# A change to a kernel

A Trainium2 kernel in raw Bass. Each change is traced through the code before it is run; then its result is given, and at the end why.

## The inputs

From the reference program:

~~~python
kernel_name = 'mk_decoder_postln_d1_seqx_r4_24ba00'
~~~

The reference program's inputs, by name, type and shape:

~~~text
x: float32 [8, 256, 256]
ctx_1024: float32 [8, 256, 256]
L0_attn_W_kv: float32 [256, 64]
L0_attn_g_kv: float32 [64]
L0_attn_W_kdec: float32 [64, 256]
L0_attn_W_vdec: float32 [64, 256]
L0_attn_W_q: float32 [256, 128]
L0_attn_W_qdec: float32 [128, 256]
L0_attn_W_krope: float32 [256, 512]
L0_attn_W_qrope: float32 [128, 512]
L0_attn_W_o: float32 [256, 256]
L0_xattn_W: float32 [256, 256]
L0_xattn_b: float32 [256]
L0_ffn_Wg: float32 [256, 8]
L0_ffn_bg: float32 [8]
L0_ffn_W1: float32 [8, 256, 1024]
L0_ffn_b1: float32 [8, 1024]
L0_ffn_W2: float32 [8, 1024, 256]
L0_ffn_b2: float32 [8, 256]
~~~

## The kernel

This version passes the check below. Parts that the changes do not touch are left out, as marked.

~~~python
import concourse.bass as bass
from concourse import mybir
from contextlib import ExitStack
F32 = mybir.dt.float32
F16 = mybir.dt.float16
BF16 = mybir.dt.bfloat16
I32 = mybir.dt.int32
ACT = mybir.ActivationFunctionType
ALU = mybir.AluOpType
AX = mybir.AxisListType
P = 128
B, T, D = 8, 256, 256
TT = T // P
DC = D // P
H = 16
HD = D // H
RD = 32
QK = 64
KVR, QR = 64, 128
E, F = 8, 1024
EW = 2 * D * F // P
# ... lines 22 to 28 stand in the diff
N_TILES = (2 * TOK + E * (P - 1)) // P
ROWS = TOK + P
W_SCALE = 64.0
RMS_EPS, LN_EPS = 1e-6, 1e-5
SELF_SCALE = float(HD + RD) ** -0.5
CROSS_SCALE = float(HD) ** -0.5
C_COS = 0
# ... lines 36 to 44 left out
C_LANE = C_TILE + N_TILES
C_TOK1 = C_LANE + P
C_DUMMY = C_TOK1 + NT
C_ALL = C_DUMMY + 1
BEHIND = {"x_transpose": 0, "latents": 0, "latents_scale": 0, "kv_transpose": 0, "values": 0, "qk": 0, "rot": 0,
# ... lines 50 to 60 stand in the diff
    6: [("cross_scale", 0), ("cross_max", 2), ("cross_max", 3)],
# ... lines 62 to 92 stand in the diff
        return sum(u in names for u, _ in listed)
    here = i if isinstance(i, int) else None
    inside = units(here)
    n = count(inside[:inside.index(unit)])
    if here is not None:
        return (sum(count(units(j)) for j in range(i)) + n) // per
    steady = count(STEP)
    return i * (steady // per) + (sum(count(units(j)) for j in range(LOOP0)) + n - LOOP0 * steady) // per
def decoder_layer(nc, x, ctx_in, w_kv, g_kv, w_q, wq_heads, wk_content, wk_rope, wv, wo, wx,
                  xb, wg, bg, w_exp, b1t, b2, table, out, x2_rows, acc_rows):
    stack = ExitStack()
    with stack:
        def sb(name, shape, dt=F32):
            return stack.enter_context(nc.sbuf_tensor(name, shape, dt))
        def sem(name):
            return stack.enter_context(nc.semaphore(name))
        tab = sb("tab", [P, C_ALL])
# ... lines 110 to 121 left out
        wph = sb("wph", [P, W_ALL], F16)
        wpl = sb("wpl", [P, W_ALL], F16)
        wo_sb = sb("wo_sb", [P, DC, D])
        wx_sb = sb("wx_sb", [P, DC, D])
        wg_sb = sb("wg_sb", [P, DC, E])
        g_sb = sb("g_sb", [KVR, 1])
# ... lines 128 to 137 stand in the diff
        xTh = xT[:, 0:T].bitcast(F16).rearrange("p (c t) -> p c t", c=DC)
        xTl = xT[:, T:2 * T].bitcast(F16).rearrange("p (c t) -> p c t", c=DC)
        qch, qcl = sb("qch", [P, T], F16), sb("qcl", [P, T], F16)
        kvn = sb("kvn", [P, TT, KVR])
        kvh, kvl = sb("kvh", [KVR, T], F16), sb("kvl", [KVR, T], F16)
        v_sb = lo_tail[:, 2048:3072].rearrange("p (t h d) -> p t h d", t=TT, h=H)
# ... lines 144 to 146 left out
        qk = hi_tail[:, 0:4096].rearrange("p (g a t) -> p g a t", g=H // 2, a=2)
# ... lines 148 to 158 left out
        probs = sb("probs", [P, 4, 2 * T])
        oP = sb("oP", [P, 4, T])
        rec = sb("rec", [P, TT, H])
        o_tok = sb("o_tok", [P, TT, D])
        oT = sb("oT", [P, DC, T])
# ... lines 164 to 170 stand in the diff
        x2 = sb("x2", [P, TT, D])
        x2T = sb("x2T", [P, DC, T])
        swap = [sb(f"swap{i}", [P, 2, T]) for i in range(2)] + [x2T]
        logits = sb("logits", [P, NT, E])
        wstage0 = sb("wstage0", [P, PIECE])
# ... lines 176 to 188 left out
        tile_e = sb("tile_e", [P, N_TILES], I32)
        wstage = [wstage0[:, :], wpl[:, 0:2 * PIECE].bitcast(F32)]
# ... lines 191 to 193 left out
        idx_s = [sb(f"idx_s{i}", [P, 1], I32) for i in range(2)]
        xparts = xT[:, :].bitcast(F16).rearrange("p (u k c t) -> p u k c t", u=2, k=2, c=DC)
        xh = [xparts[:, i, 0, :, :] for i in range(2)]
        xl = [xparts[:, i, 1, :, :] for i in range(2)]
        act = probs[:, :, :].rearrange("p a n -> p (a n)").rearrange("p (u f t) -> p u f t", u=2, f=FC)
# ... lines 199 to 205 stand in the diff
        W_RAW = [(W_KV, W_KR), (W_KR, W_KC), (W_KC, W_ALL)]
        wraw = hi_tail[:, 0:W_ALL]
        bank = [stack.enter_context(nc.psum_tensor(f"bank{i}", [P, 512], F32)) for i in range(8)]
        ps_s, ps_t, ps_o, ps_m = bank[0:2], bank[2:4], bank[4:6], bank[6:8]
        ps_qk = ps_s + ps_t + ps_s + ps_t
        ps_sh = [ps_s[i][:, :].bitcast(F16) for i in range(2)]
# ... lines 212 to 215 left out
        w_ld = [sem(f"wstage_loaded{i}") for i in range(2)]
        w_hi, w_lo = sem("w_high_done"), sem("w_low_done")
        pe_xT, a_xT, v_xT = sem("pe_x_transposed"), sem("xT_high"), sem("xT_low")
        pe_qkv, a_qc, v_qc = sem("pe_latents"), sem("qc_high"), sem("qc_low")
        a_ss, v_kvn = sem("kv_squares"), sem("kv_normed")
# ... lines 221 to 228 stand in the diff
        pe_t, a_p = sem("pe_scoresT"), sem("probs_ready")
        pe_pv, a_o = sem("pe_pv"), sem("pv_copied")
        pe_n1 = [sem(f"pe_out_by_token{i}") for i in range(2)]
        v_n1 = [sem(f"out_normed{i}") for i in range(2)]
# ... lines 233 to 239 left out
        v_x2, x2_st = sem("x2_ready"), sem("x2_stored")
# ... lines 241 to 251 left out
        pe_h, a_g = sem("pe_hidden"), sem("hidden_act")
        v_ah, v_al = sem("hidden_high"), sem("hidden_low")
        pe_y, v_yt, v_y = sem("pe_expert_out"), sem("expert_biased"), sem("expert_weighted")
# ... lines 255 to 257 left out
        def raw(at, n, rows=P):
# ... lines 259 to 274 left out
        LATE = (E - EARLY) * PIECES
        x_rows = x.rearrange("b (t p) d -> p (b t) d", p=P)
        c_rows = ctx_in.rearrange("b (t p) d -> p (b t) d", p=P)
        w_pieces = w_exp.rearrange("n p f -> p n f")
# ... lines 279 to 289 stand in the diff
            with engine.Fori(LOOP0, LOOP1) as i:
                step(i, None)
            for i in range(LOOP1, LAST_STEP):
                step(i, i)
        block = stack.enter_context(nc.Block())
        @block.sync
        def _(sp):
            sp.dma_start(x_sb[:, :, :], x_rows[:, 0:TT, :]).then_inc(x_ld, 16)
            sp.dma_start(loads[0][0], loads[0][1]).then_inc(c_ld, 16)
            for dst, src in raw_loads:
                sp.dma_start(dst, src).then_inc(r_ld, 16)
            for dst, src in loads[1:]:
                sp.dma_start(dst, src).then_inc(c_ld, 16)
            sp.wait_ge(c_ms, 1)
            sp.dma_start(x2_rows[TOK:ROWS, :], oP[:, 0, :]).then_inc(x2_st, 16)
            sp.dma_start(acc_rows[TOK:ROWS, :], oP[:, 0, :]).then_inc(x2_st, 16)
            sp.wait_ge(x2_st, 32)
            def step(i, i0):
                if i0 is None or 1 <= i0 < B:
                    sp.wait_ge(pe_xT, i)
                    sp.dma_start(x_sb[:, :, :], x_rows[:, bass.ds(i * TT, TT), :]).then_inc(x_ld, 16)
                if i0 is None or 1 <= i0 <= B:
                    c = i - 1
# ... lines 313 to 322 stand in the diff
            each_step(sp, step)
            sp.wait_ge(x2_st, 32 * (B + 1))
            sp.dma_start(b2_sb, b2.rearrange("e d -> (e d)").partition_broadcast(P)).then_inc(b2_ld, 16)
            for j in range(LATE):
                sp.wait_ge(w_lo, EARLY * PIECES + 1 + max(j - 1, 0))
                sp.dma_start(wstage[j % 2].unsqueeze(1), w_pieces[:, EARLY * PIECES + j:EARLY * PIECES + j + 1, :]).then_inc(w_ld[j % 2], 16)
            sp.wait_ge(sc_st, 16 * N_TILES)
            for k in range(4):
                sp.dma_start(fin[:, 4 * k:4 * k + 4, :], acc_st_rows[:, 4 * k:4 * k + 4, :]).then_inc(f_ld[k], 16)
            for k in range(4):
                sp.wait_ge(v_f, k + 1)
                sp.dma_start(out_rows[:, 4 * k:4 * k + 4, :], fin[:, 4 * k:4 * k + 4, :]).then_inc(f_st, 16)
            sp.wait_ge(f_st, 64)
        @block.gpsimd
        def _(pool):
# ... lines 338 to 346 left out
            def inverse_root(value):
                roots["n"] += 1
                pool.wait_ge(v_var, roots["base"] + roots["n"])
                nc.gpsimd.tensor_tensor(value, value, minus_half[:, 0:value.shape[1]], ALU.pow).then_inc(p_rs, 1)
            def step(i, i0):
                if i0 is None:
                    start, roots["base"], roots["n"] = roots["n"], i * 3 + (roots["n"] - 3 * LOOP0), 0
                for u, k in units(i0):
# ... lines 355 to 368 stand in the diff
                        pool.wait_ge(v_x1, b + 1)
                        pool.wait_ge(a_x1h, b + 1)
                        nc.gpsimd.tensor_tensor(
                            x1s[:, :, :, HD:2 * HD].rearrange("p t h d -> p (t h) d"),
                            x1[:, :, :].rearrange("p t (h d) -> p (t h) d", d=HD),
                            x1s[:, :, :, 0:HD].rearrange("p t h d -> p (t h) d"), ALU.subtract).then_inc(p_x1l, 1)
                    elif u == "context":
                        pool.wait_ge(a_ch, b + 1)
                        nc.gpsimd.tensor_tensor(
                            cs[:, :, :, 2 * HD:3 * HD].rearrange("p t h d -> p (t h) d"),
                            ctx_raw[:, :, :].rearrange("p t (h d) -> p (t h) d", d=HD),
                            cs[:, :, :, 0:HD].rearrange("p t h d -> p (t h) d"), ALU.subtract).then_inc(p_cl, 1)
                    elif u == "keep":
                        if i0 is None or before("cross_out", i, (u, k)):
                            pool.wait_ge(v_r[1], i - 2)
                        nc.gpsimd.tensor_tensor(x1_prev[:, :, :], x1[:, :, :], xb_sb[:, :].unsqueeze(1).broadcast_to([P, TT, D]),
                                                ALU.add).then_inc(p_prev, 1)
# ... lines 386 to 390 left out
            def gather(n, u, gate):
                if gate is not None:
                    pool.wait_ge(pe_ft, gate)
                first = gate is None
                nc.gpsimd.tensor_copy(idx_g[u][:, :], slot_row[:, bass.ds(n, 1)]).then_inc(p_ix0 if first else p_ix, 1)
                pool.wait_ge(x2_st, 32 * (B + 1))
                pool.wait_ge(p_ix0 if first else p_ix, n + 1 if first else gate)
                nc.gpsimd.indirect_dma_start(
                    out=xg[u], out_offset=None, in_=x2_rows[:, :],
                    in_offset=bass.IndirectOffsetOnAxis(ap=idx_g[u][:, 0:1], axis=0)).then_inc(g_ld[u], 16)
            def scatter(n, u, after):
                pool.wait_ge(v_y, n + 1)
                if after is not None:
                    pool.wait_ge(sc_st, after)
                nc.gpsimd.tensor_copy(idx_s[u][:, :], slot_row[:, bass.ds(n, 1)]).then_inc(p_ixs, 1)
                pool.wait_ge(x2_st, 32 * (B + 1))
                pool.wait_ge(p_ixs, n + 1)
                nc.gpsimd.indirect_dma_start(
                    out=acc_rows[:, :], out_offset=bass.IndirectOffsetOnAxis(ap=idx_s[u][:, 0:1], axis=0),
                    in_=yb[u], in_offset=None, compute_op=ALU.add).then_inc(sc_st, 16)
# ... lines 411 to 422 left out
            pool.wait_ge(sc_st, 16 * N_TILES)
# ... lines 424 to 426 left out
        def _(act_e):
            act_e.wait_ge(r_ld, 16 * N_RAW)
            for at, end in W_RAW:
                rows = KVR if at == W_KC else P
                nc.scalar.activation(wph[0:rows, at:end], wraw[0:rows, at:end], ACT.Copy, scale=W_SCALE).then_inc(pw_hi, 1)
# ... lines 432 to 446 stand in the diff
                        act_e.wait_ge(pe_xT, b + 1)
                        nc.scalar.activation(xTh.rearrange("p c t -> p (c t)"), ps_m[0][:, :], ACT.Copy).then_inc(a_xT, 1)
                    elif u == "latents":
                        act_e.wait_ge(pe_qkv, b + 1)
                        for t in range(TT):
                            if t:
                                act_e.wait_ge(a_ss, b * TT + t)
                            nc.scalar.activation(sq[:, :], ps_m[0][:, t * KVR:(t + 1) * KVR], ACT.Square, scale=1.0 / W_SCALE,
                                                 accum_out=ss[:, t:t + 1]).then_inc(a_ss, 1)
                        nc.scalar.activation(qch[:, :], ps_m[1][:, 0:T], ACT.Copy, scale=1.0 / W_SCALE).then_inc(a_qc, 1)
                    elif u == "values":
# ... lines 458 to 470 stand in the diff
                        nc.scalar.activation(part(x1s, 2), by_head(x1[:, :, :]), ACT.Copy)
                        nc.scalar.activation(part(x1s, 0), by_head(x1[:, :, :]), ACT.Copy).then_inc(a_x1h, 1)
                    elif u == "context":
                        act_e.wait_ge(ctx_ld, b * 16 + 16)
                        nc.scalar.activation(part(cs, 1), by_head(ctx_raw[:, :, :]), ACT.Copy)
                        nc.scalar.activation(part(cs, 0), by_head(ctx_raw[:, :, :]), ACT.Copy).then_inc(a_ch, 1)
                    elif u == "values_in":
                        if i0 is None or before("cross_pv", i, (u, k)):
                            act_e.wait_ge(pe_pv, before(PV, i, (u, k)))
                        nc.scalar.activation(part(c_sb, 0), by_head(ctx_raw[:, :, :]), ACT.Copy).then_inc(a_cv, 1)
                    elif u in ("cross_exp", "self_exp"):
                        cross = u == "cross_exp"
                        at = before(EXP, i, (u, k))
                        act_e.wait_ge(pe_t, at + 1)
                        if k % 4 == 0 and (i0 is None or at):
                            act_e.wait_ge(pe_pv, before(EXP, i, (u, k), per=4))
# ... lines 487 to 494 stand in the diff
                        n_other = before(("self_norm", "cross_norm")[other], i, (u, k))
                        if k == 0 and (i0 is None or n_other):
                            act_e.wait_ge(pe_n1[other], n_other)
                        nc.scalar.activation(oP[:, k, :], ps_o[k % 2][:, 0:T], ACT.Copy).then_inc(a_o, 1)
                    elif u == "stack_transpose":
                        act_e.wait_ge(pe_xc, b * 4 + k + 1)
                        nc.scalar.activation(xc[:, 2 * k:2 * k + 2, :, :].rearrange("p g a t -> p (g a t)"), ps_sh[k % 2],
                                             ACT.Copy).then_inc(a_xc, 1)
                    elif u in ("self_back", "cross_back"):
                        a = 0 if u == "self_back" else 1
                        act_e.wait_ge(pe_n2[a], b + 1)
                        nc.scalar.activation(oT[:, :, :].rearrange("p c t -> p (c t)"), ps_m[0][:, :], ACT.Copy).then_inc(a_n2[a], 1)
                    elif u == "x2_transpose":
                        act_e.wait_ge(pe_x2T, b + 1)
                        nc.scalar.activation(x2T[:, :, :].rearrange("p c t -> p (c t)"), ps_m[0][:, :], ACT.Copy).then_inc(a_x2T, 1)
                        act_e.wait_ge(v_x2, b + 1)
                        rows = bass.ds(b * TT, TT)
                        act_e.dma_start(x2_st_rows[:, rows, :], x2[:, :, :]).then_inc(x2_st, 16)
                        act_e.dma_start(acc_st_rows[:, rows, :], x2[:, :, :]).then_inc(x2_st, 16)
            each_step(act_e, step)
# ... lines 515 to 521 stand in the diff
                nc.scalar.activation(xh[u].rearrange("p c t -> p (c t)"), bank[u][:, 0:D], ACT.Copy).then_inc(a_xh, 1)
            def hidden(n, u, e, half):
                act_e.wait_ge(pe_h, n * 2 + half + 1)
                for f in range(4 * half, 4 * half + 4):
                    last = nc.scalar.activation(
                        act[:, u, f, :], bank[2 + 2 * u + half][:, (f % 4) * P:(f % 4 + 1) * P], ACT.Gelu,
                        bias=b1_sb[:, bass.ds(e * FC + f, 1)], scale=1.0 / W_SCALE)
                last.then_inc(a_g, 1)
            def tile(n, u, split, following=True):
                e = act_e.value_load(tile_e[0:1, bass.ds(n, 1)], min_val=0, max_val=E - 1)
                if split is not None:
                    act_e.wait_ge(v_al, split)
                hidden(n, u, e, 0)
                if following:
                    slots_high(n + 1, 1 - u)
                hidden(n, u, e, 1)
# ... lines 538 to 548 left out
        def _(dve):
            chain = {"n": 0, "base": 0}
            roots = {"n": 0, "base": 0}
            def link(ins, plain=False):
                chain["n"] += 1
                ins.then_inc(v_ch, 1)
                dve.wait_ge(v_ch, chain["base"] + chain["n"])
# ... lines 556 to 560 left out
            def root_ready():
                dve.wait_ge(p_rs, roots["base"] + roots["n"])
# ... lines 563 to 567 left out
            nc.vector.memset(mx2[:, :], 0.0).then_inc(w_lo, 1)
# ... lines 569 to 573 left out
            nc.vector.tensor_copy(mask_b[:, :], tab[:, C_MASK:C_MASK + P])
            nc.vector.tensor_copy(maskt_b[:, :], tab[:, C_MASKT:C_MASKT + P])
            nc.vector.tensor_copy(up_b[:, :], tab[:, C_UP:C_UP + P]).then_inc(c_bf, 1)
            for n, (at, end) in enumerate(W_RAW):
                dve.wait_ge(pw_hi, n + 1)
                rows = KVR if at == W_KC else P
# ... lines 580 to 590 stand in the diff
                link(last, plain=True)
                for t in range(TT):
                    last = nc.vector.bn_aggr(mv[:, t, :], stats[:, t, :])
                link(last)
                inverse_root(nc.vector.tensor_scalar(rstd[:, :], mv[:, :, 1], LN_EPS, None, ALU.add))
            def layer_norm_scale(a, done):
# ... lines 597 to 600 left out
                last.then_inc(done, 1)
# ... lines 602 to 614 left out
                nc.vector.tensor_copy(mT[a][:, :], ps_m[0][:, 0:T // 2].bitcast(BF16)).then_inc(v_mT[a], 1)
            VCH, VROOT = 7, 3
            def step(i, i0):
                if i0 is None:
# ... lines 619 to 625 stand in the diff
                        dve.wait_ge(a_xT, b + 1)
                        nc.vector.tensor_tensor(xTl.rearrange("p c t -> p (c t)"), ps_m[0][:, :],
                                                xTh.rearrange("p c t -> p (c t)"), ALU.subtract).then_inc(v_xT, 1)
                    elif u == "latents":
                        dve.wait_ge(a_ss, b * TT + TT)
                        inverse_root(nc.vector.tensor_scalar(rs[:, :], ss[:, :], 1.0 / KVR, RMS_EPS, ALU.mult, ALU.add))
                    elif u == "latents_scale":
# ... lines 633 to 638 left out
                        nc.vector.scalar_tensor_tensor(qcl[:, :], ps_m[1][:, 0:T], 1.0 / W_SCALE, qch[:, :], ALU.mult,
                                                       ALU.subtract).then_inc(v_qc, 1)
                    elif u == "kv_transpose":
                        dve.wait_ge(pe_kvT, b + 1)
                        nc.vector.tensor_scalar(kvh[:, :], ps_m[0][0:KVR, 0:T], g_sb[:, 0:1], None, ALU.mult).then_inc(v_kvh, 1)
                        dve.wait_ge(v_kvh, b + 1)
                        nc.vector.scalar_tensor_tensor(kvl[:, :], ps_m[0][0:KVR, 0:T], g_sb[:, 0:1], kvh[:, :], ALU.mult,
# ... lines 646 to 673 stand in the diff
                        nc.vector.tensor_scalar(nm[:, 0], mx[:, :, 0].rearrange("p (n a) -> p a n", a=2), -1.0, None, ALU.mult)
                        link(nc.vector.tensor_tensor(mx2[:, :], mx[:, :, 1], mx[:, :, 2], ALU.max))
                        nc.vector.tensor_scalar(nm[:, 1], mx2[:, :].rearrange("p (n a) -> p a n", a=2), -1.0, None,
                                                ALU.mult).then_inc(v_nm[0], 1)
# ... lines 678 to 682 left out
                    elif u == "self_out":
# ... lines 684 to 687 left out
                        nc.vector.tensor_tensor(x1[:, :, :].rearrange("p t d -> p (t d)"), ps_m[1][:, :],
                                                x_res[:, :, :].rearrange("p t d -> p (t d)"), ALU.add).then_inc(v_r[0], 1)
# ... lines 690 to 693 left out
                    elif u == "cross_max":
                        dve.wait_ge(s_full, before(FULL, i, (u, k)) + 1)
                        nc.vector.tensor_reduce(mxc[:, k, :], ps_s[k % 2][:, :].rearrange("p (a k) -> p a k", a=2),
                                                axis=AX.X, op=ALU.max).then_inc(s_used, 1)
                    elif u == "cross_maxT":
                        dve.wait_ge(s_used, before(MAX, i, (u, k)))
# ... lines 700 to 705 left out
                    elif u == "cross_out":
                        dve.wait_ge(pe_w[1], b + 1)
                        dve.wait_ge(x2_st, b * 32 + 32)
                        dve.wait_ge(p_prev, b + 1)
                        nc.vector.tensor_tensor(x2[:, :, :].rearrange("p t d -> p (t d)"), ps_m[1][:, :],
                                                x1_prev[:, :, :].rearrange("p t d -> p (t d)"), ALU.add).then_inc(v_r[1], 1)
# ... lines 712 to 715 left out
                    elif u == "logits":
                        dve.wait_ge(pe_lg, b + 1)
                        nc.vector.tensor_tensor(logits[:, bass.ds(b * TT, TT), :],
                                                ps_m[1][:, 0:TT * E].rearrange("p (t e) -> p t e", e=E),
                                                bg_sb[:, :].unsqueeze(1).broadcast_to([P, TT, E]), ALU.add).then_inc(v_lg, 1)
# ... lines 721 to 744 left out
            first, second = rt[4], rt[5]
# ... lines 746 to 773 left out
            nc.vector.tensor_scalar(tile_e[:, :], slot_t[0][:, :], float(E - 1), None, ALU.min).then_inc(v_te, 1)
# ... lines 775 to 793 left out
            for s, (k, t) in enumerate(steps):
# ... lines 795 to 799 left out
                nc.vector.tensor_scalar(oh_tile[s % 2][:, N_TILES:], tab[:, C_TILE:C_TILE + N_TILES], tilenos[k][:, t:t + 1],
                                        weight[k][:, t:t + 1], ALU.is_equal, ALU.mult).then_inc(v_oh, 1)
# ... lines 802 to 807 left out
            nc.vector.tensor_scalar(slot_row[:, :], slot_t[2][:, :], -1.0, None, ALU.add).then_inc(v_rows, 1)
            dve.wait_ge(v_rows, 1)
            def low_slots(n, u):
                dve.wait_ge(a_xh, n + 1)
                nc.vector.tensor_tensor(xl[u].rearrange("p c t -> p (c t)"), bank[u][:, 0:D],
                                        xh[u].rearrange("p c t -> p (c t)"), ALU.subtract).then_inc(v_xl, 1)
            def split_hidden(n, u, half):
                dve.wait_ge(a_g, n * 2 + half + 1)
                at = slice(4 * half, 4 * half + 4)
                nc.vector.tensor_copy(ah[:, u, at, :], act[:, u, at, :]).then_inc(v_ah, 1)
                dve.wait_ge(v_ah, n * 2 + half + 1)
                nc.vector.tensor_tensor(al[:, u, at, :], act[:, u, at, :], ah[:, u, at, :], ALU.subtract).then_inc(v_al, 1)
            def weigh(n, u, after):
                e = dve.value_load(tile_e[0:1, bass.ds(n, 1)], min_val=0, max_val=E - 1)
                dve.wait_ge(pe_y, n + 1)
                if after is not None:
# ... lines 824 to 830 stand in the diff
                if following:
# ... lines 832 to 838 stand in the diff
            tile(0, 0, False)
            tile(1, 1)
            weigh(0, 0, None)
            tile(2, 0)
            weigh(1, 1, None)
            with dve.Fori(0, (N_TILES - 5) // 2) as j:
# ... lines 845 to 852 left out
            for k in range(4):
                dve.wait_ge(f_ld[k], 16)
                at = slice(4 * k, 4 * k + 4)
# ... lines 856 to 868 left out
        def _(pe):
            mm = nc.tensor.matmul
# ... lines 871 to 908 left out
            def project_heads(a, w):
                for t in range(TT):
                    for c in range(DC):
                        last = mm(ps_m[1][:, t * D:(t + 1) * D], oT[:, c, t * P:(t + 1) * P], w[:, c, :],
# ... lines 913 to 922 stand in the diff
                    b = i - BEHIND[u]
                    def seen(names):
                        return before(names, i, (u, k))
                    if u == "x_transpose":
# ... lines 927 to 936 left out
                    elif u == "latents":
# ... lines 938 to 942 left out
                        for t in range(TT):
                            at = slice(t * P, (t + 1) * P)
# ... lines 945 to 957 left out
                    elif u == "values":
                        pe.wait_ge(v_qc, b + 1)
                        pe.wait_ge(v_kvT, b + 1)
                        for t in range(TT):
                            at = slice(t * P, (t + 1) * P)
# ... lines 963 to 981 left out
                    elif u == "self_max":
# ... lines 983 to 994 left out
                        mm(s[:, 2 * P:3 * P], ident_b[:, :], mask_b[:, :], start=False, stop=True,
                           skip_group_check=True).then_inc(s_full, 1)
# ... lines 997 to 1006 left out
                    elif u == "self_exp":
# ... lines 1008 to 1020 left out
                        mm(s[:, T:T + P], ident_b[:, :], maskt_b[:, :], start=False, stop=True,
                           skip_group_check=True).then_inc(pe_t, 1)
# ... lines 1023 to 1067 left out
                    elif u == "stack_transpose":
# ... lines 1069 to 1076 left out
                        for n, hp in enumerate((2 * k, 2 * k + 1)):
                            for a, src in enumerate((x1s, cs)):
                                for t in range(TT):
                                    at = n * 2 * T + a * T + t * P
# ... lines 1081 to 1084 left out
                    elif u == "cross_max":
# ... lines 1086 to 1093 left out
                        last.then_inc(s_full, 1)
# ... lines 1095 to 1118 left out
            for s in range(2 * NT):
                pe.wait_ge(v_oh, s + 1)
                mm(bank[2][:, 0:2 * N_TILES], oh_lane[s % 2], oh_tile[s % 2], start=(s == 0),
                   stop=(s == 2 * NT - 1)).then_inc(pe_slot, 1)
            pe.wait_ge(v_rows, 1)
            def slots_in(n, u, loaded):
                pe.wait_ge(g_ld[u], loaded)
# ... lines 1126 to 1179 stand in the diff
    lane = np.arange(P)
    inv = 1.0 / 10000.0 ** (np.arange(0, RD, 2, dtype=np.float32) / RD)
    freqs = np.outer(np.arange(T, dtype=np.float32), inv).astype(np.float32)
    r = lane % QK - (QK - RD)
    rot = r >= 0
    i = np.where(rot, r, 0) % (RD // 2)
# ... lines 1186 to 1228 left out
~~~

## The check

Each version is built for the chip and then run in the instruction-level simulator with its race detector on. The run must end, and the outputs must be finite and agree with the reference within bounds. A version can fail by a data race, a semaphore race, a deadlock, NaN or inf, wrong values, a read of memory that it has not written, or a refusal by the build. The simulator fills memory that was never written with NaN and refuses most reads of bytes that still belong to an earlier tile.

## Change 1, to the kernel above

~~~diff
--- before.py
+++ after.py
@@ -22,7 +22,6 @@
 PIECE = F
 PIECES = EW // PIECE
 EARLY = 5
-FIRST, PER_ROW = (1, 2, 2), 3
 FC = F // P
 NT = B * TT
 TOK = B * T
@@ -50,11 +49,12 @@
           "self_max": 0, "self_maxT": 0,
           "self_exp": 1, "self_pv": 1, "self_norm": 1, "self_back": 1, "self_out": 1, "self_scale": 1, "context": 1,
           "values_in": 2, "stack_transpose": 2, "cross_max": 2, "cross_maxT": 2, "cross_exp": 2, "cross_pv": 2, "keep": 2,
+          "split_high": 0, "split_low": 0,
           "cross_norm": 3, "cross_back": 3, "cross_out": 3, "cross_scale": 3, "x2_transpose": 3, "logits": 3}
 _AFTER_SELF_EXP = {
     0: [("stack_transpose", 1)],
-    1: [("cross_back", 0)],
-    2: [("stack_transpose", 2)],
+    1: [("cross_back", 0), ("split_high", 0)],
+    2: [("stack_transpose", 2), ("split_low", 0)],
     3: [("stack_transpose", 3)],
     4: [("self_pv", 0), ("cross_out", 0)],
     5: [("cross_max", 0), ("cross_max", 1)],
@@ -62,31 +62,30 @@
     7: [("x2_transpose", 0), ("cross_max", 4), ("cross_max", 5)],
     8: [("self_pv", 1), ("keep", 0), ("cross_max", 6), ("cross_max", 7)],
     9: [("x_transpose", 0), ("logits", 0), ("cross_max", 8), ("cross_max", 9)],
-    10: [("latents", 0), ("cross_max", 10)],
+    10: [("latents", 0), ("cross_max", 10), ("split_high", 1)],
     11: [("latents_scale", 0), ("cross_max", 11)],
     12: [("self_pv", 2), ("kv_transpose", 0), ("cross_max", 12)],
     13: [("cross_max", 13), ("cross_max", 14)],
-    14: [("cross_max", 15), ("qk", 0)],
-    15: [("cross_maxT", 0), ("qk", 1), ("self_pv", 3), ("values", 0), ("qk", 2), ("rot", 0), ("qk", 3), ("rot", 1),
-         ("self_norm", 0), ("qk", 4), ("rot", 2), ("qk", 5), ("self_back", 0), ("rot", 3), ("qk", 6), ("rot", 4),
-         ("self_out", 0), ("qk", 7)]}
+    14: [("cross_max", 15), ("split_low", 1), ("qk", 0)],
+    15: [("cross_maxT", 0), ("qk", 1), ("self_pv", 3), ("values", 0), ("qk", 2), ("rot", 0), ("self_norm", 0), ("qk", 3),
+         ("rot", 1), ("qk", 4), ("self_back", 0), ("rot", 2), ("qk", 5), ("self_out", 0), ("rot", 3), ("qk", 6),
+         ("split_high", 2), ("rot", 4), ("qk", 7)]}
 STEP = [("values_in", 0), ("stack_transpose", 0), ("cross_norm", 0)]
 STEP += [_u for _h in range(H) for _u in [("self_exp", _h)] + _AFTER_SELF_EXP[_h]]
 for _h in range(H + 3):
     STEP += [("cross_exp", _h)] if _h < H else []
-    STEP += [("rot", 5 + _h)] if _h < 3 else []
-    STEP += [("self_scale", 0)] if _h == 2 else []
+    STEP += [("self_scale", 0)] if _h == 1 else []
+    STEP += [("rot", 5 + _h // 2)] if _h in (0, 2, 4) else []
     STEP += [("cross_pv", _h // 4 - 1)] if _h % 4 == 0 and _h else []
     STEP += [("self_max", _h - 3)] if _h >= 3 else []
-    STEP += [("context", 0)] if _h == 6 else []
+    STEP += [{4: ("split_low", 2), 6: ("context", 0), 9: ("split_high", 3), 12: ("split_low", 3)}[_h]] if _h in (4, 6, 9, 12) else []
 STEP += [("self_maxT", 0)]
 LOOP0, LOOP1 = max(BEHIND.values()), B
 LAST_STEP = LOOP1 + LOOP0
 EXP, PV, MAX = ("self_exp", "cross_exp"), ("self_pv", "cross_pv"), ("self_max", "cross_max")
 FULL = ("qk",) + MAX
-COS_POOL = (1, 3, 5, 7)
 def units(i0):
-    return [(u, k) for u, k in STEP if i0 is None or 0 <= i0 - BEHIND[u] < B]
+    return [(u, k) for u, k in STEP if i0 is None or 0 <= i0 - BEHIND[u] < B and not u.startswith("split")]
 def before(names, i, unit, per=1):
     names = (names,) if isinstance(names, str) else names
     def count(listed):
@@ -128,10 +127,18 @@
         xb_sb = sb("xb_sb", [P, D])
         bg_sb = sb("bg_sb", [P, E])
         b1_sb = sb("b1_sb", [P, E * FC])
-        whi = sb("whi", [P, E * EW], F16)
-        wlo = sb("wlo", [P, E * EW], F16)
-        hi_tail = whi[:, EARLY * EW:E * EW].bitcast(F32)
-        lo_tail = wlo[:, EARLY * EW:E * EW].bitcast(F32)
+        EW2, W2_AT = 2 * EW, 2 * DC * F
+        w_sb = sb("w_sb", [P, E * EW2], F16)
+        tail = w_sb[:, EARLY * EW2:E * EW2].bitcast(F32)
+        hi_tail, lo_tail = tail[:, 0:(E - EARLY) * EW // 2], tail[:, (E - EARLY) * EW // 2:(E - EARLY) * EW]
+        def piece_parts(e, j):
+            if j < DC:
+                return [w_sb[:, bass.ds(e * EW2 + (a * DC * F + j * F), F)] for a in range(2)]
+            at = e * EW2 + (W2_AT + (j - DC) * 2 * PIECE)
+            both = w_sb[:, bass.ds(at, 2 * PIECE)].rearrange("p (f a d) -> p f a d", a=2, d=D)
+            return [both[:, :, a, :] for a in range(2)]
+        def staged(stage, j):
+            return stage if j < DC else stage.rearrange("p (f d) -> p f d", d=D)
         x_sb = sb("x_sb", [P, TT, D])
         x_res = sb("x_res", [P, TT, D])
         xT = sb("xT", [P, DC * T])
@@ -164,7 +171,7 @@
         stats = sb("stats", [P, TT, 6])
         mv = sb("mv", [P, TT, 2])
         rstd = sb("rstd", [P, TT])
-        spare = sb("spare", [P, 1 + H // 2])
+        spare = sb("spare", [P, 1])
         minus_half = sb("minus_half", [P, 4])
         x1 = sb("x1", [P, TT, D])
         x1_prev = sb("x1_prev", [P, TT, D])
@@ -199,7 +206,7 @@
         ah = wpl[:, 0:2 * FC * P].rearrange("p (u f t) -> p u f t", u=2, f=FC)
         al = wpl[:, 2 * FC * P:4 * FC * P].rearrange("p (u f t) -> p u f t", u=2, f=FC)
         yb = [x_res[:, i, :] for i in range(2)]
-        fin = whi[:, 0:NT * D * 2].bitcast(F32).rearrange("p (t d) -> p t d", d=D)
+        fin = w_sb[:, 0:NT * D * 2].bitcast(F32).rearrange("p (t d) -> p t d", d=D)
         fst = sb("fst", [P, NT, 6])
         fmv = sb("fmv", [P, NT, 2])
         frs = sb("frs", [P, NT])
@@ -221,8 +228,8 @@
         pe_kvT, v_kvh, v_kvT = sem("pe_kv_transposed"), sem("kv_high"), sem("kv_low")
         pe_v, a_v = sem("pe_values"), sem("values_ready")
         s_full, s_used = sem("score_bank_filled"), sem("score_bank_used")
-        p_sin, v_qk, a_qkb = sem("qk_sin_done"), sem("qk_ready"), sem("qk_bf16_ready")
-        v_sw, a_cp = sem("qk_swapped"), sem("qk_copied")
+        p_sin, p_qk, a_qkb = sem("qk_sin_done"), sem("qk_ready"), sem("qk_bf16_ready")
+        v_sw = sem("qk_swapped")
         v_nm = [sem(f"neg_max_ready{i}") for i in range(2)]
         pe_mT = [sem(f"pe_max_transposed{i}") for i in range(2)]
         v_mT = [sem(f"maxT_ready{i}") for i in range(2)]
@@ -279,11 +286,6 @@
         x2_st_rows = x2_rows[0:TOK, :].rearrange("(t p) d -> p t d", p=P)
         acc_st_rows = acc_rows[0:TOK, :].rearrange("(t p) d -> p t d", p=P)
         out_rows = out.rearrange("b (t p) d -> p (b t) d", p=P)
-        def pieces_at(i):
-            if isinstance(i, int) and i < LOOP0:
-                return sum(FIRST[:i]), FIRST[i]
-            at = i * PER_ROW + (sum(FIRST) - LOOP0 * PER_ROW)
-            return at, PER_ROW if not isinstance(i, int) or i < LOOP1 else 0
         def each_step(engine, step):
             for i in range(LOOP0):
                 step(i, i)
@@ -313,10 +315,10 @@
                     sp.wait_ge(a_cv, i)
                     sp.wait_ge(p_cl, i)
                     sp.dma_start(ctx_raw[:, :, :], c_rows[:, bass.ds(c * TT, TT), :]).then_inc(ctx_ld, 16)
-                first, n = pieces_at(i)
-                for j in range(n):
-                    sp.wait_ge(w_lo, first + j + 1)
-                    sp.dma_start(wstage[0].unsqueeze(1), w_pieces[:, bass.ds(first + j, 1), :]).then_inc(w_ld[0], 16)
+                for j in range(PIECES if i0 is None else 0):
+                    p = i * PIECES + (j - LOOP0 * PIECES)
+                    sp.wait_ge(w_lo, p + 1)
+                    sp.dma_start(wstage[0].unsqueeze(1), w_pieces[:, bass.ds(p, 1), :]).then_inc(w_ld[0], 16)
                 if i0 is None or i0 < B:
                     sp.wait_ge(v_r[0], i + 1)
                     sp.dma_start(x_res[:, :, :], x_rows[:, bass.ds(i * TT, TT), :]).then_inc(xr_ld, 16)
@@ -355,14 +357,13 @@
                     b = i - BEHIND[u]
                     if u == "latents":
                         inverse_root(rs[:, :])
-                    elif u == "qk":
+                    elif u == "rot":
                         pool.wait_ge(v_sw, b * (H // 2) + k + 1)
-                        if k in COS_POOL:
-                            nc.gpsimd.tensor_tensor(qk[:, k, :, :], qk[:, k, :, :],
-                                                    tab[:, C_COS:C_COS + T].unsqueeze(1).broadcast_to([P, 2, T]), ALU.mult)
                         nc.gpsimd.tensor_tensor(
                             swap[k % 3][:, :, :], swap[k % 3][:, :, :],
                             tab[:, C_SIN:C_SIN + T].unsqueeze(1).broadcast_to([P, 2, T]), ALU.mult).then_inc(p_sin, 1)
+                        pool.wait_ge(p_sin, b * (H // 2) + k + 1)
+                        nc.gpsimd.tensor_tensor(qk[:, k, :, :], qk[:, k, :, :], swap[k % 3][:, :, :], ALU.add).then_inc(p_qk, 1)
                     elif u in ("self_out", "cross_out"):
                         inverse_root(rstd[:, :])
                     elif u == "self_scale":
@@ -432,15 +433,14 @@
             act_e.wait_ge(c_ld, 16 * N_LOADS)
             act_e.wait_ge(c_ms, 1)
             act_e.wait_ge(pw_lo, 3)
-            def split_high(stage, loaded, p):
+            def split_high(stage, loaded, e, j):
                 act_e.wait_ge(w_ld[stage], loaded)
-                nc.scalar.activation(whi[:, bass.ds(p * PIECE, PIECE)], wstage[stage], ACT.Copy, scale=W_SCALE).then_inc(w_hi, 1)
+                nc.scalar.activation(piece_parts(e, j)[0], staged(wstage[stage], j), ACT.Copy, scale=W_SCALE).then_inc(w_hi, 1)
             def by_head(a):
                 return a.rearrange("p t (h d) -> p (t h) d", d=HD)
             def part(a, n):
                 return a[:, :, :, n * HD:(n + 1) * HD].rearrange("p t h d -> p (t h) d")
             def step(i, i0):
-                first, n = pieces_at(i)
                 for u, k in units(i0):
                     b = i - BEHIND[u]
                     if u == "x_transpose":
@@ -458,13 +458,8 @@
                         act_e.wait_ge(pe_v, b + 1)
                         nc.scalar.activation(part(v_sb, 0), ps_m[1][:, :].rearrange("p (s d) -> p s d", d=HD), ACT.Copy,
                                              scale=1.0 / W_SCALE).then_inc(a_v, 1)
-                    elif u == "qk":
-                        if k in COS_POOL:
-                            act_e.wait_ge(s_full, before(FULL, i, (u, k)) + 1)
-                            nc.scalar.activation(qk[:, k, :, :].rearrange("p a t -> p (a t)"), ps_qk[k][:, :],
-                                                 ACT.Copy).then_inc(a_cp, 1)
                     elif u == "rot":
-                        act_e.wait_ge(v_qk, b * (H // 2) + k + 1)
+                        act_e.wait_ge(p_qk, b * (H // 2) + k + 1)
                         nc.scalar.activation(qk_b[:, k, :, :], qk[:, k, :, :], ACT.Copy).then_inc(a_qkb, 1)
                     elif u == "self_scale":
                         act_e.wait_ge(v_x1, b + 1)
@@ -487,8 +482,8 @@
                         cols = 2 * T if cross else 3 * P
                         nc.scalar.activation(probs[:, k % 4, 0:cols], ps_t[k % 2][:, 0:cols], ACT.Exp,
                                              scale=CROSS_SCALE if cross else SELF_SCALE).then_inc(a_p, 1)
-                    elif u == "self_max" and k % 4 == 2 and k // 4 < n:
-                        split_high(0, (first + k // 4) * 16 + 16, first + k // 4)
+                    elif u == "split_high":
+                        split_high(0, (i * PIECES + (k + 1 - LOOP0 * PIECES)) * 16, i - LOOP0, k)
                     elif u in ("cross_pv", "self_pv"):
                         act_e.wait_ge(pe_pv, before(PV, i, (u, k)) + 1)
                         other = 0 if u == "cross_pv" else 1
@@ -515,7 +510,7 @@
             act_e.wait_ge(v_rl, 1)
             nc.scalar.activation(rt[1], rt[0], ACT.Exp).then_inc(a_re, 1)
             for j in range(LATE):
-                split_high(j % 2, ((EARLY * PIECES if j % 2 == 0 else 0) + j // 2 + 1) * 16, EARLY * PIECES + j)
+                split_high(j % 2, ((EARLY * PIECES if j % 2 == 0 else 0) + j // 2 + 1) * 16, EARLY + j // PIECES, j % PIECES)
             act_e.wait_ge(v_te, 1)
             def slots_high(n, u):
                 act_e.wait_ge(pe_ft, n + 1)
@@ -580,11 +575,10 @@
                 nc.vector.scalar_tensor_tensor(wpl[0:rows, at:end], wraw[0:rows, at:end], W_SCALE, wph[0:rows, at:end],
                                                ALU.mult, ALU.subtract).then_inc(pw_lo, 1)
             dve.wait_ge(pw_lo, 3)
-            def split_low(stage, p):
-                dve.wait_ge(w_hi, p + 1)
-                at = bass.ds(p * PIECE, PIECE)
-                nc.vector.scalar_tensor_tensor(wlo[:, at], wstage[stage], W_SCALE, whi[:, at],
-                                               ALU.mult, ALU.subtract).then_inc(w_lo, 1)
+            def split_low(stage, done, e, j):
+                dve.wait_ge(w_hi, done)
+                hi, lo = piece_parts(e, j)
+                nc.vector.scalar_tensor_tensor(lo, staged(wstage[stage], j), W_SCALE, hi, ALU.mult, ALU.subtract).then_inc(w_lo, 1)
             def layer_norm(a):
                 for t in range(TT):
                     last = nc.vector.bn_stats(stats[:, t, :], a[:, t, :])
@@ -619,7 +613,6 @@
                     chain0, roots0 = chain["n"], roots["n"]
                     chain["base"], chain["n"] = i * VCH + (chain0 - VCH * LOOP0), 0
                     roots["base"], roots["n"] = i * VROOT + (roots0 - VROOT * LOOP0), 0
-                first, n = pieces_at(i)
                 for u, k in units(i0):
                     b = i - BEHIND[u]
                     if u == "x_transpose":
@@ -646,28 +639,18 @@
                                                        ALU.subtract).then_inc(v_kvT, 1)
                     elif u == "qk":
                         if k >= 3:
-                            dve.wait_ge(v_qk, b * (H // 2) + k - 2)
-                        if k in COS_POOL:
-                            dve.wait_ge(a_cp, b * len(COS_POOL) + COS_POOL.index(k) + 1)
-                            nc.vector.memset(spare[:, 1 + k:2 + k], 0.0)
-                            pair = qk[:, k, :, :].rearrange("p a t -> p (a t)")
-                        else:
-                            dve.wait_ge(s_full, before(FULL, i, (u, k)) + 1)
-                            pair = ps_qk[k][:, :]
-                            nc.vector.tensor_tensor(qk[:, k, :, :], pair.rearrange("p (a t) -> p a t", a=2),
-                                                    tab[:, C_COS:C_COS + T].unsqueeze(1).broadcast_to([P, 2, T]), ALU.mult)
-                        nc.vector.stream_shuffle(swap[k % 3][:, :, :].rearrange("p a t -> p (a t)"), pair,
+                            dve.wait_ge(p_qk, b * (H // 2) + k - 2)
+                        dve.wait_ge(s_full, before(FULL, i, (u, k)) + 1)
+                        nc.vector.tensor_tensor(qk[:, k, :, :], ps_qk[k][:, :].rearrange("p (a t) -> p a t", a=2),
+                                                tab[:, C_COS:C_COS + T].unsqueeze(1).broadcast_to([P, 2, T]), ALU.mult)
+                        nc.vector.stream_shuffle(swap[k % 3][:, :, :].rearrange("p a t -> p (a t)"), ps_qk[k][:, :],
                                                  [(j + 16) % 32 for j in range(32)]).then_inc(v_sw, 1)
-                    elif u == "rot":
-                        dve.wait_ge(p_sin, b * (H // 2) + k + 1)
-                        nc.vector.tensor_tensor(qk[:, k, :, :], qk[:, k, :, :], swap[k % 3][:, :, :],
-                                                ALU.add).then_inc(v_qk, 1)
                     elif u == "self_max":
                         dve.wait_ge(s_full, before(FULL, i, (u, k)) + 1)
                         nc.vector.tensor_reduce(mx[:, k, :], ps_s[k % 2][:, 0:3 * P].rearrange("p (a k) -> p a k", a=3),
                                                 axis=AX.X, op=ALU.max).then_inc(s_used, 1)
-                        if k % 4 == 3 and k // 4 < n:
-                            split_low(0, first + k // 4)
+                    elif u == "split_low":
+                        split_low(0, i * PIECES + (k + 1 - LOOP0 * PIECES), i - LOOP0, k)
                     elif u == "self_maxT":
                         dve.wait_ge(s_used, before(MAX, i, (u, k)))
                         nm = negm[0][:, :, :].rearrange("p t (a n) -> p t a n", a=2)[:, :, :, 0:H // 2]
@@ -824,7 +807,10 @@
                     dve.wait_ge(sc_st, after)
                 nc.vector.scalar_tensor_tensor(yb[u], bank[6 + u][:, 0:D], 1.0 / W_SCALE,
                                                b2_sb[:, bass.ds(e * D, D)], ALU.mult, ALU.add).then_inc(v_yt, 1)
-                dve.wait_ge(v_yt, n + 1)
+                dve.wait_ge(v_yt, n * 2 + 1)
+                nc.vector.scalar_tensor_tensor(yb[u], bank[6 + u][:, D:2 * D], 1.0 / W_SCALE, yb[u],
+                                               ALU.mult, ALU.add).then_inc(v_yt, 1)
+                dve.wait_ge(v_yt, n * 2 + 2)
                 nc.vector.tensor_scalar(yb[u], yb[u], slot_w[:, bass.ds(n, 1)], None, ALU.mult).then_inc(v_y, 1)
             def tile(n, u, following=True):
                 split_hidden(n, u, 0)
@@ -832,7 +818,7 @@
                     low_slots(n + 1, 1 - u)
                 split_hidden(n, u, 1)
             for j in range(LATE):
-                split_low(j % 2, EARLY * PIECES + j)
+                split_low(j % 2, EARLY * PIECES + j + 1, EARLY + j // PIECES, j % PIECES)
             dve.wait_ge(b2_ld, 16)
             low_slots(0, 0)
             low_slots(1, 1)
@@ -913,10 +899,7 @@
                                   start=(c == 0), stop=(c == DC - 1))
                 last.then_inc(pe_w[a], 1)
             def pair_read(b, k):
-                if k in COS_POOL:
-                    pe.wait_ge(a_cp, b * len(COS_POOL) + COS_POOL.index(k) + 1)
-                else:
-                    pe.wait_ge(v_sw, b * (H // 2) + k + 1)
+                pe.wait_ge(v_sw, b * (H // 2) + k + 1)
             def step(i, i0):
                 inside = i0 is None
                 for u, k in units(i0):
@@ -1126,54 +1109,67 @@
                 for c in range(DC):
                     last = nc.tensor.transpose(bank[u][:, c * P:(c + 1) * P], xg[u][:, c * P:(c + 1) * P], ident)
                 last.then_inc(pe_ft, 1)
-            def up(n, u, e):
-                mine_hi, mine_lo = whi[:, bass.ds(e * EW, EW)], wlo[:, bass.ds(e * EW, EW)]
+            def up(u, f, base):
+                o = bank[2 + 2 * u + f // 4][:, (f % 4) * P:(f % 4 + 1) * P]
+                for c in range(DC):
+                    hi = w_sb[:, bass.ds(base + (c * F + f * P), P)]
+                    lo = w_sb[:, bass.ds(base + (DC * F + c * F + f * P), P)]
+                    mm(o, hi, xh[u][:, c, :], start=(c == 0), stop=False)
+                    mm(o, hi, xl[u][:, c, :], start=False, stop=False)
+                    last = mm(o, lo, xh[u][:, c, :], start=False, stop=(c == DC - 1))
+                if f % 4 == 3:
+                    last.then_inc(pe_h, 1)
+            def down(u, f, base):
+                at = base + (W2_AT + f * 2 * D)
+                o = bank[6 + u]
+                mm(o[:, 0:2 * D], ah[:, u, f, :], w_sb[:, bass.ds(at, 2 * D)], start=(f == 0), stop=(f == FC - 1),
+                   skip_group_check=True)
+                last = mm(o[:, 0:D], al[:, u, f, :], w_sb[:, bass.ds(at, D)], start=False, stop=(f == FC - 1),
+                          skip_group_check=True)
+                if f == FC - 1:
+                    last.then_inc(pe_y, 1)
+            def expert(n):
+                return nc.tensor.snap(pe.value_load(tile_e[0:1, bass.ds(n, 1)], min_val=0, max_val=E - 1) * EW2)
+            LAG = 3
+            def tile(n, u, base, base_before, act_read, loaded, out_read):
+                following = None
                 pe.wait_ge(v_xl, n + 1)
-                for half in range(2):
-                    for f in range(4 * half, 4 * half + 4):
-                        o = bank[2 + 2 * u + half][:, (f % 4) * P:(f % 4 + 1) * P]
-                        for c in range(DC):
-                            at = slice(c * F + f * P, c * F + f * P + P)
-                            mm(o, mine_hi[:, at], xh[u][:, c, :], start=(c == 0), stop=False)
-                            mm(o, mine_hi[:, at], xl[u][:, c, :], start=False, stop=False)
-                            last = mm(o, mine_lo[:, at], xh[u][:, c, :], start=False, stop=(c == DC - 1))
-                    last.then_inc(pe_h, 1)
-            def down(n, u, e):
-                pe.wait_ge(v_al, n * 2 + 2)
-                for f in range(FC):
-                    at = bass.ds(e * EW + (DC * F + f * D), D)
-                    o = bank[6 + u][:, 0:D]
-                    mm(o, ah[:, u, f, :], whi[:, at], start=(f == 0), stop=False)
-                    mm(o, ah[:, u, f, :], wlo[:, at], start=False, stop=False)
-                    last = mm(o, al[:, u, f, :], whi[:, at], start=False, stop=(f == FC - 1))
-                last.then_inc(pe_y, 1)
-            def expert(n):
-                return pe.value_load(tile_e[0:1, bass.ds(n, 1)], min_val=0, max_val=E - 1)
-            def tile(n, u, act_read, loaded, out_read):
-                e, e_before = expert(n), expert(n - 1)
                 if act_read is not None:
                     pe.wait_ge(a_g, act_read)
-                up(n, u, e)
-                if loaded is not None:
-                    slots_in(n + 1, 1 - u, loaded)
-                if out_read is not None:
-                    pe.wait_ge(v_y, out_read)
-                down(n - 1, 1 - u, e_before)
+                for f in range(FC + LAG):
+                    if f < FC and base is not None:
+                        up(u, f, base)
+                    if f == FC // 2 and loaded is not None:
+                        slots_in(n + 1, 1 - u, loaded)
+                        following = expert(n + 1)
+                    if f == LAG and base_before is not None:
+                        pe.wait_ge(v_al, n * 2 - 1)
+                        if out_read is not None:
+                            pe.wait_ge(v_y, out_read)
+                    if f == LAG + FC // 2 and base_before is not None:
+                        pe.wait_ge(v_al, n * 2)
+                    if f >= LAG and base_before is not None:
+                        down(1 - u, f - LAG, base_before)
+                return following
             pe.wait_ge(w_lo, E * PIECES + 1)
-            e_first = expert(0)
+            at = [expert(0)]
             slots_in(0, 0, 16)
-            slots_in(1, 1, 16)
-            up(0, 0, e_first)
-            tile(1, 1, None, 32, None)
-            tile(2, 0, 2, 32, None)
+            at += [tile(0, 0, at[0], None, None, 16, None)]
+            at += [tile(1, 1, at[1], at[0], None, 32, None)]
+            tile(2, 0, at[2], at[1], 2, 32, None)
             with pe.Fori(0, (N_TILES - 5) // 2) as j:
+                e_before = expert(j * 2 + 2)
+                e = expert(j * 2 + 3)
                 for u in range(2):
-                    tile(j * 2 + 3 + u, (1 + u) % 2, j * 4 + 2 * u + 4, j * 16 + 48, j * 2 + u + 1)
-            tile(N_TILES - 2, 1, 2 * (N_TILES - 3), 16 * ((N_TILES + 1) // 2), N_TILES - 4)
-            tile(N_TILES - 1, 0, 2 * (N_TILES - 2), None, N_TILES - 3)
-            e_last = expert(N_TILES - 1)
-            pe.wait_ge(v_y, N_TILES - 2)
-            down(N_TILES - 1, 0, e_last)
+                    e_before, e = e, tile(j * 2 + 3 + u, (1 + u) % 2, e, e_before, j * 4 + 2 * u + 4, j * 16 + 48, j * 2 + u + 1)
+            N = N_TILES
+            at = [expert(N - 3), expert(N - 2)]
+            at += [tile(N - 2, 1, at[1], at[0], 2 * (N - 3), 16 * ((N + 1) // 2), N - 4)]
+            tile(N - 1, 0, at[2], at[1], 2 * (N - 2), None, N - 3)
+            pe.wait_ge(v_y, N - 2)
+            pe.wait_ge(v_al, 2 * N)
+            for f in range(FC):
+                down(0, f, at[2])
 def _table():
     import numpy as np
     t = np.zeros((P, C_ALL), np.float32)
~~~

### Trace

1. Hunks in order.
- Constants: FIRST and PER_ROW go. The STEP tables gain `split_high`/`split_low`, self_norm/back/out move among qk/rot, rot 5..7 sit at h=0,2,4, self_scale at h=1. COS_POOL goes, and `units` drops splits for integer steps.
- Buffers: `whi`/`wlo` become `w_sb`, with `piece_parts` and `staged`; `spare` shrinks; `fin` aliases `w_sb`.
- Semaphores: `v_qk` becomes `p_qk`, `a_cp` goes.
- SP: four pieces per steady step. Pool: rot does the sin multiply and the add. ACT: no PSUM copy, splits by unit.
- DVE: split_low by unit, qk always reads PSUM, rot gone, `weigh` has an extra op.
- PE: `pair_read` always uses `v_sw`; up and down interleave by f with LAG 3; down uses 512 columns.

2. Sizes. EW=4096, PIECES=4, EW2=8192, W2_AT=4096. `w_sb` has 65536 f16, 128 KiB, the two old tensors' sum. The tail is 12288 f32, split 6144/6144 as before. Up parts end at 2048+1024+1024=4096. Down pieces start at 4096 and 6144, each four chunks of hi 256 then lo 256. PE reads `W2_AT + f * 2 * D`, with hi first. The layouts agree, the last address being 7·8192+4096+3584+512=65536.

3. Do splits run the right number of times? Integer steps drop them; i=3..7 gives 5·4=20=EARLY·PIECES. SP waits `w_lo, p + 1`: p=0 is met by the mx2 memset, p=19 by 20. ACT waits (i·4+k+1-12)·16: 16 at i=3,k=0 and 320 at i=7,k=3. DVE waits w_hi 1..20. Late j=0 asks w_lo 21, and PE asks 33=1+20+12. The stage is reloaded only after the low half, which itself waited for the high half, so both stage readers are ordered.

4. Can SP's order deadlock? In step i, piece 3 needs split_low 2, at h=4. The x_res load behind it serves the next step's self_out. The ctx load, used at h=6, is ahead of the pieces. split_high 3 at h=9 comes after h=4, split_low 3 at h=12. Piece 0 of i+1 then needs that last low half, before its use after self_exp 1. No cycle.

5. Late aliasing. The late halves now mix hi and lo across both tail halves. Before any late low half, w_lo 21 lets ACT do only j=0 and 1, which write tail f32 0..1023, the qk region, as before. j=2 needs w_lo 22, after DVE's routing. Attention's readers precede logits, which routing needs. Nothing live is overwritten on the printed lines.

6. Rot chain. DVE writes qk[:,k] and then swap, with `.then_inc(v_sw, 1)` on the second op. Is qk covered when Pool waits v_sw? The Trainium skill's VectorE page says a next DVE op that is not held can start early, but by the skill's PSUM page the queue is strict FIFO; the VectorE page's stale-read cases carry no semaphore. Here the increment comes from a full op issued after the one that wrote qk, and the `mask_b`/`up_b` pair before `c_bf` relies on the same in-order completion. Pool then multiplies swap, waits `p_sin, b*8+k+1`, and adds. ACT waits `p_qk`. Counts for b=0: 1..8; for b=7: 57..64. Both Pool operands are SBUF.

7. Swap reuse. qk 3 waits p_qk 1, so rot 0 has read swap[0]; qk 7 waits p_qk 5, so rot 4 has read swap[1]. rot k-3 precedes qk k in STEP for every k≥3: rot0, qk3, rot1, qk4, ..., rot4, qk7. Across batches ACT's p_qk feeds a_qkb, and the later score units bring that to DVE. swap[2]=x2T: ACT rot 5 waited p_qk before the next x2_transpose, and DVE logits waited pe_lg before qk 2 writes it.

8. Pool order cycle? Pool self_out lies between rot 2 and rot 3. It needs DVE self_out, after DVE qk 5, which needs rot 2, already past. DVE qk 6 needs rot 3, after Pool's root. Pool self_scale at h=1 needs ACT's a_x1h and DVE's v_x1, neither needing rot 6. Closed.

9. Does self_max 0 at h=3 precede rot 7 at h=4 harmfully? If PE asked for all eight a_qkb there, ACT would block on cross_exp 4 ahead of rot 7. Lines 983 to 994, which hold PE's waits, are left out. By pair index, head k needs pair k//2: self_max 12 and above would need rot 6, self_max 14 rot 7, far later. The printed lines show no failure, but this stays open.

10. PSUM reads of qk banks. DVE is now the only reader; `v_sw` comes on the later read, so `pair_read` covers both before PE refills banks 0..3.

11. Expert tiles: N_TILES=5112//128=39, loop trips 17, n=3..36. Tile 0 loads slot 1 at f=4. ACT slots_high(1) waits pe_ft 2, and PE needs nothing from ACT behind slots_high(0) until that is issued. act_read 2(n-1): 2 at n=2, 4 at 3, 72 at 37, 74 at 38. loaded: slot 4 asks 48, slot 38 asks 320, twenty gathers. out_read n-2: 1 at n=3, 36 at n=38, then 37 for the final down.

12. LAG waits. Tile n waits v_al 2n-1 before down f=0, and 2n before f=4. These need pe_h of tile n-1, already issued, and DVE tile n-1, whose low_slots(n) was already needed for v_xl n+1. At n=1: 1 and 2, from DVE tile 0. Is ah overwritten early? DVE tile n follows weigh(n-2), which waits pe_y n-1, after down(n-2).

13. Down arithmetic: ah·[hi|lo] fills 512 fp32 columns, one bank, with start only at f=0; al·hi adds into 0:256, whose bits are set. The PSUM page of the Trainium skill gives `last_mm` no effect, so adding after `stop` is sound on the chip, and these down matmuls carry `skip_group_check=True`. up groups lie in banks 2..5, transposes in 0..1, down in 6..7, so no start clears another open group's bits.

14. weigh: first op left/64+b2, then v_yt 2n+1, add right/64, v_yt 2n+2, scale. Two increments per tile, one PSUM input each. v_y follows both PSUM reads. The sum equals the old three products.

15. Expert bases: tile n returns expert(n+1); in the loop e_before=expert(2j+2), e=expert(2j+3), then shifted. Tail: 36, 37, 38. Each base goes through `snap`, so it does not go stale. fin covers expert 0, loaded after all scatters.

16. Forecast: no fault follows from the printed lines. The riskiest new access is Pool's read and write of qk[:,k], closed by `pool.wait_ge(v_sw, b * (H // 2) + k + 1)` and the in-order DVE. The residue is the unseen a_qkb wait of step 9, which could make a deadlock. A pass is the likelier result.

Verdict before the run: it passes the check (chance of passing: 77 in 100).

### Result

The version failed with a data race.

~~~text
RaceCondition: Single-core race (core 0)
WRITE(oP) without proper synchronization with prior op READ(oP) that updates x2_stored to 32, but this WRITE only waited on x2_stored >= 0. The prior op is SDMA packets on HWDGE queue of SP (qSPDynamicHW) engines 0,1,2,3,4,5,6,7,8,9,10,11,12,13,14,15 (#16 on engine 0).
Prior Instruction I-69 :  SP DMACopy out=[dt.float32@acc_rows_set+524288:[[256, 128], [1, 256]]] in=[dt.float32@oP_set:[[1024, 128], [1, 256]]] queue=qSPDynamicHW mode=Copy oob_is_err=True cce_op=AluOpType.bypass single_packet=False ant_dge_precooked=True  update:S[x2_stored]+=16
Current Instruction I-617 : ACT Activation wait:S[pe_pv]>=1 out=[dt.float32@oP_set:[[1024, 128], [1, 256]]] in=[dt.float32@bank4_set:[[512, 128], [1, 256]], 0, 1, 0] func=ActivationFunctionType.Copy  update:S[pv_copied]++1
~~~

## Trying a fix

I-69 is SP's start-up store of `oP[:, 0, :]` into `acc_rows[TOK:ROWS, :]`, whose landing brings `x2_st` to 32. I-617 is ACT's first `oP` copy, at `self_pv` 0 of step 1; it waits `pe_pv` 1, and ACT has observed `x2_st` only at 0. SP itself waits 32 before `each_step`. Formerly `FIRST[0]` was 1: SP loaded a weight piece in step 0 after that wait, and ACT's split at `self_max` 2 waited for `w_ld[0]`, so ACT inherited the 32. Dropping splits in `units` for integer steps removes that link in steps 0 to 2. ACT needs the order, and a direct wait gives it. One start-up wait covers every later `oP` write and ACT's own `x2_st` stores; a wait inside the loop would only repeat it.

~~~diff
--- before.py
+++ after.py
@@ -433,4 +433,5 @@
             act_e.wait_ge(c_ld, 16 * N_LOADS)
             act_e.wait_ge(c_ms, 1)
+            act_e.wait_ge(x2_st, 32)
             act_e.wait_ge(pw_lo, 3)
             def split_high(stage, loaded, e, j):
~~~

Both start-up stores must land before ACT enters its steps, so the `oP` copy follows their reads. SP issues them after loads and `c_ms`, which ACT already awaits, so the new wait closes no printed cycle. Later `x2_st` increments come from ACT's own stores, issued after this wait. The residue is another order that the removed early splits supplied, or a fault in the new rotation or expert pipeline that this race hid. Chance of passing: 80 in 100.

The patched version passed the check.

The run confirms that ACT's missing order after `x2_st` 32 was this fault; the patched version was not run on a chip. The patch cures it and keeps the whole change. It gives up the overlap of ACT's step 0 with SP's two start-up stores. The same wait just before ACT's first `oP` copy, in step 1, would keep that overlap, at the price of a condition in the step; that form was not run.

## Why change 1 failed

The deciding rule is that a write must be ordered after the earlier DMAs that read its bytes, and the Trainium skill's DMA page gives the completion semaphore as that order. The writing engine may wait on it directly or be ordered after another engine that did.

On a chip nothing printed orders the pair either. The read is issued in the preamble, so a real overlap is unlikely; the effect on output is not run.

The trace in hindsight. Step 3's counts are right, but it stopped short. It saw "Integer steps drop them" and counted the twenty pieces, but never asked what else the removed early `w_ld` wait ordered for ACT. It assumed that a count that balances leaves no other duty behind. No step visited `oP`. Listing ACT's waits between its start and step 1 (`r_ld`, `c_ld`, `c_ms` and `pw_lo` in the printed preamble) would have shown that none of these four follows `x2_st`. Some lines of step 0 are left out; the message shows that no wait there brought the order either.

Step 7 also closed reuse across batches by "the later score units bring that to DVE", which rests on PE lines that are not printed; it should have stayed open. Step 16's "no fault follows from the printed lines" is false. The patched version passes, so step 9's possible deadlock did not occur in the simulator.

To carry over. When a change delays or removes a load-and-wait pair from early trips, list what the waiting engine inherited from the loading engine through it, and check that engine's first accesses to buffers that earlier DMAs read or write.
